# Packing the small parameters on the host and loading them with three DMAs on the SP queue

A Trainium2 kernel in raw Bass, reviewed for correctness before it was run.

## The reference

~~~python
import numpy as np
import jax
import jax.numpy as jnp
def _softmax(x, axis=-1):
    return jax.nn.softmax(x, axis=axis)
def _gelu(x):
    return jax.nn.gelu(x, approximate=True)
def _silu(x):
    return jax.nn.silu(x)
def _sigmoid(x):
    return jax.nn.sigmoid(x)
def _layernorm(x, axis=-1, eps=1e-5):
    m = jnp.mean(x, axis=axis, keepdims=True)
    v = jnp.var(x, axis=axis, keepdims=True)
    return (x - m) / jnp.sqrt(v + eps)
def _scatter_add(tgt, idx, src, axis=0):
    return tgt.at[idx].add(src)
def _segment_sum(src, seg, n):
    return jax.ops.segment_sum(src, seg, n)
kernel_name = 'mk_conv_seq_d1_conv_nchw16_d1334d'
def setup_inputs(seed: int = 0):
    np.random.seed(seed)
    _w = jnp.asarray
    def _rec_inputs():
        import jax
        import jax.numpy as jnp
        _gk = jax.random.key(seed)
        x = -7.109e-05 + 0.9999 * jax.random.normal(jax.random.fold_in(_gk, 1), (1, 16, 2048, 2048), jnp.float32)
        return x
    x = _rec_inputs()
    def _L0_conv_setup():
        import jax, jax.numpy as jnp
        import numpy as np
        EPS = 1e-06
        key = jax.random.key(seed)
        k0, k1, k2 = jax.random.split(key, 3)
        B, H, S, MW = (1, 16, 2048, 32)
        x = jax.random.normal(k0, (B, H, S, S), dtype=jnp.float32)
        W1 = jax.random.normal(k1, (1, MW), dtype=jnp.float32)
        b1 = jnp.zeros((MW,), dtype=jnp.float32)
        W2 = jax.random.normal(k2, (MW, H), dtype=jnp.float32) * (1.0 / np.sqrt(MW))
        b2 = jnp.zeros((H,), dtype=jnp.float32)
        c = jnp.float32(0.1)
        L_multiplier = jnp.float32(1.0)
        init_L = jnp.float32(512.0)
        return {'x': x, 'W1': W1, 'b1': b1, 'W2': W2, 'b2': b2, 'c': c, 'L_multiplier': L_multiplier, 'init_L': init_L}
    _L0_conv_all = _L0_conv_setup()
    _L0_conv_in = {k: v for k, v in _L0_conv_all.items() if k in ('W1', 'b1', 'W2', 'b2', 'c', 'L_multiplier', 'init_L', )}
    del _L0_conv_all
    return {
        "x": x,
        "L0_conv_W1": _L0_conv_in["W1"],
        "L0_conv_b1": _L0_conv_in["b1"],
        "L0_conv_W2": _L0_conv_in["W2"],
        "L0_conv_b2": _L0_conv_in["b2"],
        "L0_conv_c": _L0_conv_in["c"],
        "L0_conv_L_multiplier": _L0_conv_in["L_multiplier"],
        "L0_conv_init_L": _L0_conv_in["init_L"],
    }
def reference(x, L0_conv_W1, L0_conv_b1, L0_conv_W2, L0_conv_b2, L0_conv_c, L0_conv_L_multiplier, L0_conv_init_L):
    import jax
    import jax.numpy as jnp
    def _L0_conv_ref(x, W1, b1, W2, b2, c, L_multiplier, init_L):
        import jax, jax.numpy as jnp
        import numpy as np
        EPS = 1e-06
        S = x.shape[-1]
        idx = jnp.arange(S)
        rel = jnp.tril(idx[:, None] - idx[None, :]).astype(jnp.float32)
        threshold = jnp.abs(L_multiplier * init_L)
        pos = jnp.maximum(rel.max(axis=-1), threshold)[:, None]
        nd = jnp.log(jnp.abs(c * rel) + 1.0) / (jnp.log(jnp.abs(c * pos) + 1.0) + EPS)
        nd = nd.astype(x.dtype)
        h = jax.nn.relu(nd[..., None] * W1[0] + b1)
        bias = jnp.einsum('qkm,mh->qkh', h, W2) + b2
        return x + bias.transpose(2, 0, 1)[None]
    def _gn(v, G=8, eps=1e-5):
        B_, C_, H_, W_ = v.shape
        g = v.reshape(B_, G, C_ // G, H_, W_)
        m = jnp.mean(g, axis=(2, 3, 4), keepdims=True)
        s = jnp.var(g, axis=(2, 3, 4), keepdims=True)
        return ((g - m) / jnp.sqrt(s + eps)).reshape(v.shape)
    def _ln_c(v, eps=1e-6):
        m = jnp.mean(v, axis=1, keepdims=True)
        s = jnp.var(v, axis=1, keepdims=True)
        return (v - m) / jnp.sqrt(s + eps)
    def _ln_t(v, eps=1e-5):
        m = jnp.mean(v, axis=-1, keepdims=True)
        s = jnp.var(v, axis=-1, keepdims=True)
        return (v - m) / jnp.sqrt(s + eps)
    def _to_tokens(v):
        B_, C_, H_, W_ = v.shape
        return v.reshape(B_, C_, H_ * W_).transpose(0, 2, 1)
    def _from_tokens(t, like):
        B_, C_, H_, W_ = like.shape
        return t.transpose(0, 2, 1).reshape(B_, C_, H_, W_)
    x = _L0_conv_ref(x, L0_conv_W1, L0_conv_b1, L0_conv_W2, L0_conv_b2, L0_conv_c, L0_conv_L_multiplier, L0_conv_init_L)
    return x
_drawn_inputs = setup_inputs
def setup_inputs(seed=0):
    import zlib
    import numpy as np
    out = dict(_drawn_inputs(seed))
    spreads = {'L0_conv_b1': (0.0, 0.1), 'L0_conv_b2': (0.0, 0.1)}
    factors = {}
    for name, (base, spread) in spreads.items():
        noise = np.random.default_rng([zlib.crc32(name.encode()), seed]).standard_normal(out[name].shape)
        drawn = base * np.exp(spread * noise) if base else spread * noise
        out[name] = jnp.asarray(drawn.astype(out[name].dtype))
    for name, factor in factors.items():
        out[name] = (out[name] * factor).astype(out[name].dtype)
    return out
~~~

## The kernel before

This version passed the check below.

~~~python
from contextlib import ExitStack
import concourse.bass as bass
from concourse import mybir
ALU = mybir.AluOpType
ACT = mybir.ActivationFunctionType
F32 = mybir.dt.float32
P = 128
QUADRANT = 32
BANK = 512
def fire_bias_kernel(nc, x, W1, b1, W2, b2, c, L_multiplier, init_L, out):
    EPS = 1e-6
    _, H, S, _ = x.shape
    M = W1.shape[1]
    GROUP_ROWS = P // M
    GROUPS = P // QUADRANT
    TILE_ROWS = GROUPS * GROUP_ROWS
    TILE_HEADS = P // TILE_ROWS
    HEAD_SETS = H // TILE_HEADS
    BANDS = 8
    BAND_ROWS = S // BANDS
    TURNS = BAND_ROWS // TILE_ROWS
    TILES = BANDS * HEAD_SETS
    BUFFERS = 8
    USES = TILES // BUFFERS
    AHEAD = BUFFERS // 2
    assert M == QUADRANT and GROUP_ROWS * TILE_HEADS == QUADRANT and HEAD_SETS == 2
    ORDER = [band for n in range(BANDS // 2) for band in (n, BANDS - 1 - n)]
    WIDTH = [(band + 1) * BAND_ROWS for band in ORDER]
    SHIFT = S - GROUP_ROWS
    TABLE = SHIFT + BAND_ROWS
    with ExitStack() as ctx:
        def sb(name, shape):
            return ctx.enter_context(nc.sbuf_tensor(name, shape, F32))
        def sem(name):
            return ctx.enter_context(nc.semaphore(name))
        x_tile = sb("x_tile", [P, BUFFERS, S])
        hidden = sb("hidden", [P, 2, GROUPS, S])
        log_rel = sb("log_rel", [P, TABLE])
        row_scale = sb("row_scale", [P, S // GROUP_ROWS])
        denominator = sb("denominator", [P, S // GROUP_ROWS])
        row_in_group = sb("row_in_group", [P, 1])
        threshold = sb("threshold", [P, 1])
        abs_c = sb("abs_c", [P, 1])
        c_col = sb("c_col", [P, 1])
        multiplier_col = sb("multiplier_col", [P, 1])
        init_col = sb("init_col", [P, 1])
        W1_col = sb("W1_col", [P, 1])
        b1_col = sb("b1_col", [P, 1])
        b2_col = sb("b2_col", [P, HEAD_SETS])
        W2_rows = sb("W2_rows", [P, H])
        W2_spread = sb("W2_spread", [P, HEAD_SETS, GROUP_ROWS, TILE_HEADS])
        hidden_far = sb("hidden_far", [P, 2])
        bias_far = sb("bias_far", [P, HEAD_SETS])
        psum = ctx.enter_context(nc.psum_tensor("bias", [P, HEAD_SETS, S], F32))
        scalars_loaded = sem("scalars_loaded")
        vectors_loaded = sem("vectors_loaded")
        W2_loaded = sem("W2_loaded")
        iota_made = sem("iota_made")
        row_made = sem("row_made")
        abs_made = sem("abs_made")
        rel_made = sem("rel_made")
        pos_made = sem("pos_made")
        log_made = sem("log_made")
        denominator_made = sem("denominator_made")
        scale_made = sem("scale_made")
        zeros_made = sem("zeros_made")
        W2_ready = sem("W2_ready")
        hidden_far_ready = sem("hidden_far_ready")
        product_far_ready = sem("product_far_ready")
        bias_far_ready = sem("bias_far_ready")
        x_loaded = [sem(f"x_loaded{n}") for n in range(BUFFERS)]
        x_stored = [sem(f"x_stored{n}") for n in range(BUFFERS)]
        hidden_ready = [sem(f"hidden_ready{n}") for n in range(BANDS)]
        product_ready = [sem(f"product_ready{n}") for n in range(TILES)]
        near_added = [sem(f"near_added{n}") for n in range(TILES)]
        far_added = [sem(f"far_added{n}") for n in range(TILES)]
        def tile_of(tensor, n, turn):
            band, heads = ORDER[n // HEAD_SETS], n % HEAD_SETS
            rows = tensor[0, heads * TILE_HEADS:(heads + 1) * TILE_HEADS, band * BAND_ROWS:(band + 1) * BAND_ROWS, :]
            return rows[:, bass.ds(turn * TILE_ROWS, TILE_ROWS), :].rearrange("h r k -> r h k")
        def use(n, turn):
            return turn * USES + n // BUFFERS
        def wait_earlier(engine, done, n, back, turn):
            if n >= back:
                engine.wait_ge(done[n - back], turn + 1)
            elif not isinstance(turn, int):
                engine.wait_ge(done[n - back + TILES], turn)
        block = ctx.enter_context(nc.Block())
        @block.sync
        def _(sp):
            def load(n, turn):
                sp.dma_start(x_tile[:, n % BUFFERS, :], tile_of(x, n, turn)).then_inc(x_loaded[n % BUFFERS], 16)
            def reload(n, turn):
                sp.wait_ge(x_stored[n % BUFFERS], use(n, turn) * 16)
                load(n, turn)
            def store(n, turn):
                sp.wait_ge(near_added[n], turn + 1)
                if WIDTH[n // HEAD_SETS] < S:
                    sp.wait_ge(far_added[n], turn + 1)
                sp.dma_start(tile_of(out, n, turn), x_tile[:, n % BUFFERS, :]).then_inc(x_stored[n % BUFFERS], 16)
            for n in range(BUFFERS):
                load(n, 0)
            for n in range(TILES):
                store(n, 0)
                if n + AHEAD >= TILES:
                    reload(n + AHEAD - TILES, 1)
                elif n + AHEAD >= BUFFERS:
                    reload(n + AHEAD, 0)
            with sp.Fori(1, TURNS - 1) as turn:
                for n in range(TILES):
                    store(n, turn)
                    if n + AHEAD < TILES:
                        reload(n + AHEAD, turn)
                    else:
                        reload(n + AHEAD - TILES, turn + 1)
            for n in range(TILES):
                store(n, TURNS - 1)
                if n + AHEAD < TILES:
                    reload(n + AHEAD, TURNS - 1)
            for n in range(BUFFERS):
                sp.wait_ge(x_stored[n], TURNS * USES * 16)
        @block.gpsimd
        def _(pool):
            nc.gpsimd.iota(log_rel[:], [[-1, TABLE]], base=SHIFT, channel_multiplier=0,
                           allow_small_or_imprecise_dtypes=True).then_inc(iota_made, 1)
            nc.gpsimd.iota(denominator[:], [[GROUP_ROWS, S // GROUP_ROWS]], base=0, channel_multiplier=0,
                           allow_small_or_imprecise_dtypes=True).then_inc(iota_made, 1)
        @block.vector
        def _(dve):
            for r in range(GROUP_ROWS):
                nc.vector.memset(row_in_group[r * M:(r + 1) * M, :], float(r)).then_inc(row_made, 1)
            nc.vector.memset(W2_spread[:], 0.0).then_inc(zeros_made, 1)
            dve.wait_ge(row_made, GROUP_ROWS)
            dve.wait_ge(iota_made, 1)
            nc.vector.tensor_scalar(log_rel[:], log_rel[:], row_in_group[:, 0:1], 0.0, ALU.add, ALU.max).then_inc(rel_made, 1)
            dve.wait_ge(iota_made, 2)
            dve.wait_ge(abs_made, 2)
            nc.vector.tensor_scalar(denominator[:], denominator[:], row_in_group[:, 0:1], threshold[:, 0:1],
                                    ALU.add, ALU.max).then_inc(pos_made, 1)
            dve.wait_ge(zeros_made, 1)
            dve.wait_ge(W2_loaded, 16)
            for r in range(GROUP_ROWS):
                rows = slice(r * M, (r + 1) * M)
                nc.vector.tensor_copy(W2_spread[rows, :, r, :],
                                      W2_rows[rows, :].rearrange("m (s h) -> m s h", s=HEAD_SETS)).then_inc(W2_ready, 1)
            dve.wait_ge(log_made, 1)
            nc.vector.tensor_scalar(denominator[:], denominator[:], EPS, None, ALU.add).then_inc(denominator_made, 1)
            dve.wait_ge(denominator_made, 1)
            nc.vector.reciprocal(denominator[:], denominator[:]).then_inc(denominator_made, 1)
            dve.wait_ge(denominator_made, 2)
            nc.vector.tensor_scalar(row_scale[:], denominator[:], W1_col[:, 0:1], None, ALU.mult).then_inc(scale_made, 1)
            dve.wait_ge(product_far_ready, 1)
            nc.vector.tensor_tensor(bias_far[:], psum[:, :, 0], b2_col[:], ALU.add).then_inc(bias_far_ready, 1)
            dve.wait_ge(bias_far_ready, 1)
            def add_bias(n, turn):
                heads, width = n % HEAD_SETS, WIDTH[n // HEAD_SETS]
                dve.wait_ge(x_loaded[n % BUFFERS], (use(n, turn) + 1) * 16)
                if width < S:
                    far = x_tile[:, n % BUFFERS, width:S]
                    nc.vector.tensor_scalar(far, far, bias_far[:, heads:heads + 1], None, ALU.add).then_inc(far_added[n], 1)
                near = x_tile[:, n % BUFFERS, 0:width]
                dve.wait_ge(product_ready[n], turn + 1)
                nc.vector.scalar_tensor_tensor(near, psum[:, heads, 0:width], b2_col[:, heads:heads + 1], near,
                                               ALU.add, ALU.add).then_inc(near_added[n], 1)
            with dve.Fori(0, TURNS) as turn:
                for n in range(TILES):
                    add_bias(n, turn)
        @block.scalar
        def _(act):
            for scalar, column in ((c, c_col), (L_multiplier, multiplier_col), (init_L, init_col)):
                act.dma_start(column[:, :], bass.AP(scalar.tensor, 0, [[0, P], [1, 1]])).then_inc(scalars_loaded, 16)
            for vector, column in ((b1, b1_col), (W1, W1_col)):
                act.dma_start(column[:, :], bass.AP(vector.tensor, 0, [[0, GROUP_ROWS], [1, M], [1, 1]])).then_inc(vectors_loaded, 16)
            for heads in range(HEAD_SETS):
                act.dma_start(b2_col[:, heads:heads + 1], bass.AP(b2.tensor, heads * TILE_HEADS, [[0, TILE_ROWS], [1, TILE_HEADS], [1, 1]])).then_inc(vectors_loaded, 16)
            act.dma_start(W2_rows[:, :], bass.AP(W2.tensor, 0, [[0, GROUP_ROWS], [H, M], [1, H]])).then_inc(W2_loaded, 16)
            act.wait_ge(scalars_loaded, 3 * 16)
            nc.scalar.activation(abs_c[:], c_col[:], ACT.Abs).then_inc(abs_made, 1)
            nc.scalar.activation(threshold[:], init_col[:], ACT.Abs, scale=multiplier_col[:, 0:1]).then_inc(abs_made, 1)
            act.wait_ge(abs_made, 1)
            act.wait_ge(pos_made, 1)
            nc.scalar.activation(denominator[:], denominator[:], ACT.Ln, bias=1.0, scale=abs_c[:, 0:1]).then_inc(log_made, 1)
            act.wait_ge(rel_made, 1)
            nc.scalar.activation(log_rel[:], log_rel[:], ACT.Ln, bias=1.0, scale=abs_c[:, 0:1]).then_inc(log_made, 1)
            act.wait_ge(vectors_loaded, (2 + HEAD_SETS) * 16)
            nc.scalar.activation(hidden_far[:], b1_col[:, 0:1].to_broadcast([P, 2]), ACT.Relu).then_inc(hidden_far_ready, 1)
            act.wait_ge(log_made, 2)
            act.wait_ge(scale_made, 1)
            scales = row_scale[:, :].rearrange("p (b t g) -> p b t g", b=BANDS, g=GROUPS)
            def relu_rows(m, turn):
                band, width = ORDER[m], WIDTH[m]
                wait_earlier(act, product_ready, m * HEAD_SETS + HEAD_SETS - 1, 2 * HEAD_SETS, turn)
                for g in range(GROUPS):
                    first = SHIFT - band * BAND_ROWS - (TURNS - 1) * TILE_ROWS - g * GROUP_ROWS
                    logs = log_rel[:, first:first + (TURNS - 1) * TILE_ROWS + width]
                    nc.scalar.activation(
                        hidden[:, m % 2, g, 0:width], logs[:, bass.ds((TURNS - 1 - turn) * TILE_ROWS, width)], ACT.Relu,
                        bias=b1_col[:, 0:1], scale=scales[:, band, bass.ds(turn, 1), g]).then_inc(hidden_ready[m], 1)
            for m in range(BANDS):
                relu_rows(m, 0)
            with act.Fori(1, TURNS) as turn:
                for m in range(BANDS):
                    relu_rows(m, turn)
        @block.tensor
        def _(pe):
            def products(heads, moving, columns):
                for g in range(GROUPS):
                    last = nc.tensor.matmul(psum[g * QUADRANT:(g + 1) * QUADRANT, heads, columns],
                                            W2_spread[:, heads, :, :].rearrange("p r h -> p (r h)"), moving(g),
                                            start=True, stop=True)
                return last
            pe.wait_ge(W2_ready, GROUP_ROWS)
            pe.wait_ge(hidden_far_ready, 1)
            for heads in range(HEAD_SETS):
                last = products(heads, lambda g: hidden_far[:], slice(0, 2))
            last.then_inc(product_far_ready, 1)
            pe.wait_ge(bias_far_ready, 1)
            def multiply(n, turn):
                m, heads = n // HEAD_SETS, n % HEAD_SETS
                if heads == 0:
                    pe.wait_ge(hidden_ready[m], (turn + 1) * GROUPS)
                wait_earlier(pe, near_added, n, HEAD_SETS, turn)
                for k in range(0, WIDTH[m], BANK):
                    columns = slice(k, min(k + BANK, WIDTH[m]))
                    last = products(heads, lambda g: hidden[:, m % 2, g, columns], columns)
                last.then_inc(product_ready[n], 1)
            for n in range(TILES):
                multiply(n, 0)
            with pe.Fori(1, TURNS) as turn:
                for n in range(TILES):
                    multiply(n, turn)
_INS = ["x", "L0_conv_W1", "L0_conv_b1", "L0_conv_W2", "L0_conv_b2", "L0_conv_c", "L0_conv_L_multiplier",
        "L0_conv_init_L"]
def kernel(**inputs):
    import numpy as _np
    import concourse.bacc as _bacc
    from concourse import mybir as _mybir
    from concourse.bass_utils import run_bass_kernel_spmd as _run
    nc = _bacc.Bacc("TRN2", target_bir_lowering=False, num_devices=1)
    arrays, args = {}, []
    for name in _INS:
        a = _np.ascontiguousarray(inputs[name])
        a = a.reshape(a.shape or (1,))
        arrays[f"in_{name}_dram"] = a
        args.append(nc.dram_tensor(f"in_{name}_dram", a.shape, _mybir.dt.from_np(a.dtype), kind="ExternalInput").ap())
    out_shape = arrays["in_x_dram"].shape
    args.append(nc.dram_tensor("out_0_dram", out_shape, _mybir.dt.float32, kind="ExternalOutput").ap())
    fire_bias_kernel(nc, *args)
    r = _run(nc, [arrays], core_ids=[0])
    return r.results[0]["out_0_dram"]
~~~

## The change

The eight small parameter loads on the scalar engine's queue become three on the sync queue. The host packs `W2`, `W1` and `b1` into one `[32, 18]` array, transposes `b2` to `[8, 2]`, and stacks the three scalars into one vector. The kernel replicates each packed array over the 128 partitions in a single DMA and takes `W2_rows`, `W1_col`, `b1_col` and the scalar columns as views of the landed tiles. ScalarE then has no DMA issue ahead of its first activations, and each load has its own semaphore.

~~~diff
--- before.py
+++ after.py
@@ -6,12 +6,12 @@
 F32 = mybir.dt.float32
 P = 128
 QUADRANT = 32
 BANK = 512
-def fire_bias_kernel(nc, x, W1, b1, W2, b2, c, L_multiplier, init_L, out):
+def fire_bias_kernel(nc, x, unit_params, b2, scalars, out):
     EPS = 1e-6
     _, H, S, _ = x.shape
-    M = W1.shape[1]
+    M = unit_params.shape[0]
     GROUP_ROWS = P // M
     GROUPS = P // QUADRANT
     TILE_ROWS = GROUPS * GROUP_ROWS
     TILE_HEADS = P // TILE_ROWS
@@ -40,22 +40,20 @@
         denominator = sb("denominator", [P, S // GROUP_ROWS])
         row_in_group = sb("row_in_group", [P, 1])
         threshold = sb("threshold", [P, 1])
         abs_c = sb("abs_c", [P, 1])
-        c_col = sb("c_col", [P, 1])
-        multiplier_col = sb("multiplier_col", [P, 1])
-        init_col = sb("init_col", [P, 1])
-        W1_col = sb("W1_col", [P, 1])
-        b1_col = sb("b1_col", [P, 1])
+        scalar_cols = sb("scalar_cols", [P, 3])
+        c_col, multiplier_col, init_col = (scalar_cols[:, i:i + 1] for i in range(3))
+        unit_rows = sb("unit_rows", [P, H + 2])
+        W2_rows, W1_col, b1_col = unit_rows[:, 0:H], unit_rows[:, H:H + 1], unit_rows[:, H + 1:H + 2]
         b2_col = sb("b2_col", [P, HEAD_SETS])
-        W2_rows = sb("W2_rows", [P, H])
         W2_spread = sb("W2_spread", [P, HEAD_SETS, GROUP_ROWS, TILE_HEADS])
         hidden_far = sb("hidden_far", [P, 2])
         bias_far = sb("bias_far", [P, HEAD_SETS])
         psum = ctx.enter_context(nc.psum_tensor("bias", [P, HEAD_SETS, S], F32))
         scalars_loaded = sem("scalars_loaded")
-        vectors_loaded = sem("vectors_loaded")
-        W2_loaded = sem("W2_loaded")
+        units_loaded = sem("units_loaded")
+        b2_loaded = sem("b2_loaded")
         iota_made = sem("iota_made")
         row_made = sem("row_made")
         abs_made = sem("abs_made")
         rel_made = sem("rel_made")
@@ -97,8 +95,11 @@
                 sp.wait_ge(near_added[n], turn + 1)
                 if WIDTH[n // HEAD_SETS] < S:
                     sp.wait_ge(far_added[n], turn + 1)
                 sp.dma_start(tile_of(out, n, turn), x_tile[:, n % BUFFERS, :]).then_inc(x_stored[n % BUFFERS], 16)
+            sp.dma_start(scalar_cols[:], scalars.partition_broadcast(P)).then_inc(scalars_loaded, 16)
+            sp.dma_start(unit_rows[:], bass.AP(unit_params.tensor, 0, [[0, GROUP_ROWS], [H + 2, M], [1, H + 2]])).then_inc(units_loaded, 16)
+            sp.dma_start(b2_col[:], bass.AP(b2.tensor, 0, [[0, TILE_ROWS], [HEAD_SETS, TILE_HEADS], [1, HEAD_SETS]])).then_inc(b2_loaded, 16)
             for n in range(BUFFERS):
                 load(n, 0)
             for n in range(TILES):
                 store(n, 0)
@@ -137,9 +138,9 @@
             dve.wait_ge(abs_made, 2)
             nc.vector.tensor_scalar(denominator[:], denominator[:], row_in_group[:, 0:1], threshold[:, 0:1],
                                     ALU.add, ALU.max).then_inc(pos_made, 1)
             dve.wait_ge(zeros_made, 1)
-            dve.wait_ge(W2_loaded, 16)
+            dve.wait_ge(units_loaded, 16)
             for r in range(GROUP_ROWS):
                 rows = slice(r * M, (r + 1) * M)
                 nc.vector.tensor_copy(W2_spread[rows, :, r, :],
                                       W2_rows[rows, :].rearrange("m (s h) -> m s h", s=HEAD_SETS)).then_inc(W2_ready, 1)
@@ -147,9 +148,10 @@
             nc.vector.tensor_scalar(denominator[:], denominator[:], EPS, None, ALU.add).then_inc(denominator_made, 1)
             dve.wait_ge(denominator_made, 1)
             nc.vector.reciprocal(denominator[:], denominator[:]).then_inc(denominator_made, 1)
             dve.wait_ge(denominator_made, 2)
-            nc.vector.tensor_scalar(row_scale[:], denominator[:], W1_col[:, 0:1], None, ALU.mult).then_inc(scale_made, 1)
+            nc.vector.tensor_scalar(row_scale[:], denominator[:], W1_col, None, ALU.mult).then_inc(scale_made, 1)
+            dve.wait_ge(b2_loaded, 16)
             dve.wait_ge(product_far_ready, 1)
             nc.vector.tensor_tensor(bias_far[:], psum[:, :, 0], b2_col[:], ALU.add).then_inc(bias_far_ready, 1)
             dve.wait_ge(bias_far_ready, 1)
             def add_bias(n, turn):
@@ -166,25 +168,18 @@
                 for n in range(TILES):
                     add_bias(n, turn)
         @block.scalar
         def _(act):
-            for scalar, column in ((c, c_col), (L_multiplier, multiplier_col), (init_L, init_col)):
-                act.dma_start(column[:, :], bass.AP(scalar.tensor, 0, [[0, P], [1, 1]])).then_inc(scalars_loaded, 16)
-            for vector, column in ((b1, b1_col), (W1, W1_col)):
-                act.dma_start(column[:, :], bass.AP(vector.tensor, 0, [[0, GROUP_ROWS], [1, M], [1, 1]])).then_inc(vectors_loaded, 16)
-            for heads in range(HEAD_SETS):
-                act.dma_start(b2_col[:, heads:heads + 1], bass.AP(b2.tensor, heads * TILE_HEADS, [[0, TILE_ROWS], [1, TILE_HEADS], [1, 1]])).then_inc(vectors_loaded, 16)
-            act.dma_start(W2_rows[:, :], bass.AP(W2.tensor, 0, [[0, GROUP_ROWS], [H, M], [1, H]])).then_inc(W2_loaded, 16)
-            act.wait_ge(scalars_loaded, 3 * 16)
-            nc.scalar.activation(abs_c[:], c_col[:], ACT.Abs).then_inc(abs_made, 1)
-            nc.scalar.activation(threshold[:], init_col[:], ACT.Abs, scale=multiplier_col[:, 0:1]).then_inc(abs_made, 1)
+            act.wait_ge(scalars_loaded, 16)
+            nc.scalar.activation(abs_c[:], c_col, ACT.Abs).then_inc(abs_made, 1)
+            nc.scalar.activation(threshold[:], init_col, ACT.Abs, scale=multiplier_col).then_inc(abs_made, 1)
             act.wait_ge(abs_made, 1)
             act.wait_ge(pos_made, 1)
             nc.scalar.activation(denominator[:], denominator[:], ACT.Ln, bias=1.0, scale=abs_c[:, 0:1]).then_inc(log_made, 1)
             act.wait_ge(rel_made, 1)
             nc.scalar.activation(log_rel[:], log_rel[:], ACT.Ln, bias=1.0, scale=abs_c[:, 0:1]).then_inc(log_made, 1)
-            act.wait_ge(vectors_loaded, (2 + HEAD_SETS) * 16)
-            nc.scalar.activation(hidden_far[:], b1_col[:, 0:1].to_broadcast([P, 2]), ACT.Relu).then_inc(hidden_far_ready, 1)
+            act.wait_ge(units_loaded, 16)
+            nc.scalar.activation(hidden_far[:], b1_col.to_broadcast([P, 2]), ACT.Relu).then_inc(hidden_far_ready, 1)
             act.wait_ge(log_made, 2)
             act.wait_ge(scale_made, 1)
             scales = row_scale[:, :].rearrange("p (b t g) -> p b t g", b=BANDS, g=GROUPS)
             def relu_rows(m, turn):
@@ -194,9 +189,9 @@
                     first = SHIFT - band * BAND_ROWS - (TURNS - 1) * TILE_ROWS - g * GROUP_ROWS
                     logs = log_rel[:, first:first + (TURNS - 1) * TILE_ROWS + width]
                     nc.scalar.activation(
                         hidden[:, m % 2, g, 0:width], logs[:, bass.ds((TURNS - 1 - turn) * TILE_ROWS, width)], ACT.Relu,
-                        bias=b1_col[:, 0:1], scale=scales[:, band, bass.ds(turn, 1), g]).then_inc(hidden_ready[m], 1)
+                        bias=b1_col, scale=scales[:, band, bass.ds(turn, 1), g]).then_inc(hidden_ready[m], 1)
             for m in range(BANDS):
                 relu_rows(m, 0)
             with act.Fori(1, TURNS) as turn:
                 for m in range(BANDS):
@@ -228,23 +223,24 @@
                 multiply(n, 0)
             with pe.Fori(1, TURNS) as turn:
                 for n in range(TILES):
                     multiply(n, turn)
-_INS = ["x", "L0_conv_W1", "L0_conv_b1", "L0_conv_W2", "L0_conv_b2", "L0_conv_c", "L0_conv_L_multiplier",
-        "L0_conv_init_L"]
 def kernel(**inputs):
-    import numpy as _np
-    import concourse.bacc as _bacc
-    from concourse import mybir as _mybir
-    from concourse.bass_utils import run_bass_kernel_spmd as _run
-    nc = _bacc.Bacc("TRN2", target_bir_lowering=False, num_devices=1)
-    arrays, args = {}, []
-    for name in _INS:
-        a = _np.ascontiguousarray(inputs[name])
-        a = a.reshape(a.shape or (1,))
-        arrays[f"in_{name}_dram"] = a
-        args.append(nc.dram_tensor(f"in_{name}_dram", a.shape, _mybir.dt.from_np(a.dtype), kind="ExternalInput").ap())
-    out_shape = arrays["in_x_dram"].shape
-    args.append(nc.dram_tensor("out_0_dram", out_shape, _mybir.dt.float32, kind="ExternalOutput").ap())
-    fire_bias_kernel(nc, *args)
-    r = _run(nc, [arrays], core_ids=[0])
-    return r.results[0]["out_0_dram"]
+    import numpy as np
+    import concourse.bacc as bacc
+    from concourse.bass_utils import run_bass_kernel_spmd
+    x, W1, b1, W2, b2, c, L_multiplier, init_L = (np.asarray(inputs[name]) for name in (
+        "x", "L0_conv_W1", "L0_conv_b1", "L0_conv_W2", "L0_conv_b2", "L0_conv_c", "L0_conv_L_multiplier",
+        "L0_conv_init_L"))
+    arrays = {
+        "x": np.ascontiguousarray(x),
+        "unit_params": np.concatenate([W2, W1.reshape(-1, 1), b1.reshape(-1, 1)], axis=1),
+        "b2": np.ascontiguousarray(b2.reshape(2, -1).T),
+        "scalars": np.stack([c, L_multiplier, init_L]),
+    }
+    nc = bacc.Bacc("TRN2", target_bir_lowering=False, num_devices=1)
+    args = [nc.dram_tensor(name, a.shape, mybir.dt.from_np(a.dtype), kind="ExternalInput").ap()
+            for name, a in arrays.items()]
+    out = nc.dram_tensor("out", x.shape, F32, kind="ExternalOutput").ap()
+    fire_bias_kernel(nc, *args, out)
+    r = run_bass_kernel_spmd(nc, [arrays], core_ids=[0])
+    return r.results[0]["out"]
~~~

## The check

The check is the build for the chip, then a run in the instruction-level simulator with its race detector on. The run must end, and the outputs must be finite and agree with the reference within bounds. The ways it can end:

A. it passes
B. a data race: two accesses to the same memory (SBUF, PSUM or DRAM) that nothing orders, a PSUM bank conflict among them
C. a semaphore race: a wait that different increments can meet, or an increment or clear that is not ordered with a wait and can change what the wait sees
D. deadlock or hang: instructions wait on each other for ever, whether the build finds the cycle, the simulator stops, or the run times out
E. NaN or inf turns up in an output or on the way
F. wrong values: finite, but they differ from the reference by more than the check allows
G. a read of memory that was never written or still holds another tile's data, or an access out of bounds
H. the build refuses the kernel: no space, an operand or instruction that the hardware rules do not allow, or a check of the builder such as low-precision accumulation
I. the chip stops the program with an error

## The review, before the run

**Constants.** `M`=32 (now `unit_params.shape[0]`), `GROUP_ROWS`=4, `GROUPS`=4, `TILE_ROWS`=16, `TILE_HEADS`=8, `HEAD_SETS`=2, `H`=16.

**Ordering of the new loads.** Each tile has one writer and one semaphore with one increment of 16.
- `scalar_cols` is read only by the two `ACT.Abs` activations, after `act.wait_ge(scalars_loaded, 16)`. DVE sees only their results, after `dve.wait_ge(abs_made, 2)`.
- `unit_rows` on DVE: the `W2_spread` copies follow `dve.wait_ge(units_loaded, 16)`. The `row_scale` multiply by `W1_col` comes later on the same engine, and `W1_col` lands with the same DMA. The earlier version had no direct DVE wait for `W1_col`, so this is stronger.
- `unit_rows` on ACT: `hidden_far` and every `relu_rows` use `b1_col` after `act.wait_ge(units_loaded, 16)`.
- `b2_col` is read by `bias_far` and `add_bias`, both after `dve.wait_ge(b2_loaded, 16)`. The old transitive order through ACT and PE is gone, but this wait replaces it.
- No parameter tile is rewritten, so there is no write-after-read hazard.

**Semaphores.** `vectors_loaded` and `W2_loaded` have no remaining users. The new thresholds equal the complete count of one DMA, so no partial sum of several DMAs can meet them.

**Deadlock.** SP issues the three loads before any wait.
- ACT needs `pos_made`. DVE gives it after `abs_made` 2, which needs only the scalars.
- DVE needs `log_made` 1, which ACT gives after `pos_made`.
- `product_far_ready` needs `W2_ready` 4 and `hidden_far_ready`. ACT reaches the latter after `rel_made` and `units_loaded`, both independent of the DVE wait.
- DVE gives `scale_made` before it blocks on `product_far_ready`. There is no cycle.

**Layouts.**
- `unit_params` is `[W2 | W1 | b1]` with row pitch 18. The source `[[0, 4], [18, 32], [1, 18]]` gives partition r*32+m row m. Columns 0:16, 16 and 17 match the three views.
- `b2.reshape(2, -1).T` puts `b2[s*8+h]` at h*2+s. The source `[[0, 16], [2, 8], [1, 2]]` gives partition r*8+h column s that value, matching the output tile's `r h` order and the old loads.
- `np.stack([c, L_multiplier, init_L])` has shape (3,), in the order the generator unpacks. `partition_broadcast(P)` should give `[[0, 128], [1, 3]]` against `[128, 3]`.
- A three-dimension source against a `[128, n]` destination was already accepted for `W2_rows`.

**Operands.** The views are access patterns, and the old code already sliced patterns again (`logs[:, bass.ds(...)]`, `rows[:, bass.ds(...), :]`). Partition step 18 is one row of `unit_rows`, as the Trainium skill's SBUF page requires of dim 0. The per-partition scalars are fp32 at 4-byte offsets. `W2_rows[rows, :]` starts on the same quadrant as its output. `b1_col.to_broadcast([P, 2])` still broadcasts a size-1 last dim.

**Host side.** The dict order x, unit_params, b2, scalars matches the signature, followed by `out`. All arrays are float32. `np.concatenate` on a row-major `W2` yields row-major data. `mybir` and `F32` are module globals. DRAM names do not collide with on-chip names.

**Unchanged and already proven.** The x ring of 8 buffers, PSUM reuse, `hidden` double buffering, loop trip counts and numerics are untouched. Three extra DMAs ahead of the first x loads change timing only. The new tiles replace ones of equal or larger total size, so SBUF space is not at issue.

**Least trusted place.** `scalars.partition_broadcast(P)` is the one builder method not used before. It should prepend a zero-step dim to the one-dimensional pattern. The re-sliced `W2_rows[rows, :].rearrange(...)` comes next; 16 contiguous columns split cleanly into 2 by 8.

A 92%, B 2%, C 0.5%, D 0.5%, E 0.5%, F 1.5%, G 0.5%, H 2%, I 0.5%.

Forecast: A

## The result

The version passed the check.

## Why

Inside the kernel function, the change alters how the small parameters reach SBUF and which waits cover them. The version before it passed, and the x ring, the buffering of `hidden`, the PSUM hand-offs and the loops over turns and tiles keep their structure. What had to hold again is ordering, layout and the set of operands the builder accepts.

**`b2_col`, the place most exposed.** Before, its order came through a chain. ACT waited `vectors_loaded` to 64 before `hidden_far`, PE waited `hidden_far_ready`, and DVE waited `product_far_ready`. In the new code the wait in front of `hidden_far` is on `units_loaded`, so that chain no longer covers b2. The line `dve.wait_ge(b2_loaded, 16)` ahead of `bias_far` takes its place. It also covers every `add_bias`, which comes later on the same engine. Without that line the read would be ordered by nothing (not run).

**`unit_rows`.** One DMA fills it, and both readers wait for the full count: `dve.wait_ge(units_loaded, 16)` and `act.wait_ge(units_loaded, 16)`. This gives DVE a wait on the DMA that fills `W1_col`, which the earlier version lacked in front of the read. There, DVE read `W1_col` with no wait on `vectors_loaded`: `log_made` reaches 1 on ACT before ACT's wait on that semaphore. The DMA waits in front of the read were `scalars_loaded`, reached through ACT, and `W2_loaded`. Both belong to other DMAs, the W2 load being issued later on the same queue. The Trainium skill's "DMA: Bandwidth & Descriptors" page says completion on one issuing engine is not first in, first out. That version still passed, so a pass of this check does not prove that every such read is covered by a wait on its own DMA. Why it passed there is not shown.

**Semaphore counts.** `scalars_loaded`, `units_loaded` and `b2_loaded` each receive one increment of 16 and are waited on at 16. No partial sum of several DMAs can meet a wait.

**Progress.** SP issues the three loads before its first wait. `pos_made` needs `abs_made` 2, which needs only the scalars. `hidden_far_ready` needs `log_rel` and `units_loaded`. DVE gives `scale_made` before it blocks on `b2_loaded` and `product_far_ready`.

**Layouts.** `[[0, GROUP_ROWS], [H + 2, M], [1, H + 2]]` puts row m, 18 values, on partition r*32+m. Columns 0:16, 16 and 17 are W2, W1 and b1, in the order of the `np.concatenate`.

For b2 the host transposes to `[8, 2]`, so element h*2+s holds `b2[s*8+h]`. The source `[[0, 16], [2, 8], [1, 2]]` delivers it to partition r*8+h, column s. Leaving out `.T` would deliver `b2[h*2+s]`, finite but permuted (not run).

`np.stack([c, L_multiplier, init_L])` follows the order of the unpacking. Exchanging c with the multiplier would change the logarithms. Exchanging the multiplier with `init_L` would not, since only the absolute value of their product is used.

**Operands.** The pass shows that `partition_broadcast(P)` and the re-sliced views, such as `W2_rows[rows, :].rearrange(...)` and `b1_col.to_broadcast([P, 2])`, are accepted and give the right values.

**Not settled.** The result is a bare pass. It gives no error margin and no times, so whether moving the loads to SP shortens the start, or delays the first x loads, is unknown.

## On a chip

A simulator pass leaves open the order in which real DMAs land, and how long the first x loads sit behind the three parameter loads on SP. For the order, the new waits take each DMA's full increment of 16, which the skill's DMA page names as the point at which all data has landed. Nothing shown measures the time.

## The review in hindsight

The forecast was right. The deciding step was noticing that "The old transitive order through ACT and PE is gone, but this wait replaces it" for `b2_col`, together with working out both packed layouts index by index.

"The earlier version had no direct DVE wait for `W1_col`, so this is stronger" suggests that an indirect wait existed. Following `log_made` shows none on `vectors_loaded`: ACT raises it to 1 before `act.wait_ge(vectors_loaded, (2 + HEAD_SETS) * 16)`. This does not affect the forecast.

The least trusted place, `scalars.partition_broadcast(P)`, was left resting on what the method should do. Its definition is not shown, so the code alone could not close it. The pass did.

## What to carry to other kernels

When loads are merged or split, list every reader of each tile and find the wait that now covers it, because an order that used to come through another engine's wait can vanish with the regrouping. Wait for a DMA's own full increment rather than that of a later DMA on the same queue. When packing moves to the host, write out source index, partition and column for one general element of each packed array.
